# A change to a kernel

A Trainium2 kernel in raw Bass. Each change is traced through the code before it is run; then its result is given, and at the end why.

## The inputs

The reference program's inputs, by name, type and shape:

~~~text
x: float32 [100000, 64]
src: int32 [25000]
dst: int32 [25000]
edge_attr_32: float32 [25000, 32]
edge_weight: float32 [25000]
L0_gnn_W1: float32 [64, 128]
L0_gnn_b1: float32 [128]
L0_gnn_W2: float32 [128, 64]
L0_gnn_b2: float32 [64]
L1_gnn_W1: float32 [64, 128]
L1_gnn_b1: float32 [128]
L1_gnn_W2: float32 [128, 64]
L1_gnn_b2: float32 [64]
L2_gnn_W: float32 [64, 64]
L2_gnn_attn_l: float32 [64]
L2_gnn_attn_r: float32 [64]
L2_gnn_bias: float32 [64]
L3_gnn_mW1: float32 [160, 128]
L3_gnn_mb1: float32 [128]
L3_gnn_mW2: float32 [128, 64]
L3_gnn_mb2: float32 [64]
L3_gnn_uW1: float32 [128, 128]
L3_gnn_ub1: float32 [128]
L3_gnn_uW2: float32 [128, 64]
L3_gnn_ub2: float32 [64]
~~~

## The kernel

This version passes the check below. Parts that the changes do not touch are left out, as marked.

~~~python
from contextlib import ExitStack
import itertools
import concourse.bass as bass
from concourse import mybir
F32 = mybir.dt.float32
I32 = mybir.dt.int32
ALU = mybir.AluOpType
ACT = mybir.ActivationFunctionType
AX_X = mybir.AxisListType.X
N = 100000
E = 25000
D = 64
DE = 32
H = 128
R = 125
# ... lines 16 to 18 left out
TC = 4
CH = R * TC
# ... lines 21 to 39 left out
        self.sem, self.base = sem, base
class Run:
    def __init__(self, lo, hi, cols, down, rows, up, ups):
        self.lo, self.hi, self.cols, self.down, self.rows, self.up, self.ups = lo, hi, cols, down, rows, up, ups
# ... lines 44 to 90 left out
        sem, value = sem.sem, value + sem.base
    eng.wait_ge(sem, value)
def build(nc, t, out):
    ctx = ExitStack()
    with ctx:
# ... lines 96 to 121 left out
        w_top = [sb(f"w_top{s}", [128, H]) for s in range(3)]
        w_bot = [sb(f"w_bot{s}", [128, H]) for s in range(3)]
        w_dn = [sb(f"w_dn{s}", [H, 128]) for s in range(3)]
# ... lines 125 to 189 left out
        x_dn = sb("x_dn", [128, 128])
        g_out = sb("g_out", [128, 128])
# ... lines 192 to 210 left out
        l_in = [b[:, 0:CH] for b in x1_r_all[0:2] + x2_r_all[0:2]]
        l_up = [b[:, 0:CH] for b in x3_r_all[0:2] + x4_r_all]
        l_ea = [b[:, 0:CH] for b in h0_r_all + h2_r_all]
        m_r = [sb(f"m_r{i}", [R, TC * 128]) for i in range(2)]
        agg = [sb(f"agg{i}", [128, CH]) for i in range(2)]
        zx = [sb(f"zx{i}", [D + 2, CH]) for i in range(2)]
        lxT = [sb(f"lxT{i}", [128, CH]) for i in range(4)]
        lhid = [sb(f"lhid{i}", [128, CH]) for i in range(2)]
        lhid2 = [sb(f"lhid2{i}", [128, CH]) for i in range(2)]
        u_r = [sb(f"u_r{i}", [R, TC * 128]) for i in range(2)]
# ... lines 221 to 229 left out
        a_v, a_sq, a_w = u_r[0], u_r[1], l_a[2:4]
# ... lines 231 to 237 left out
        s_set = sem("sbuf_zeroed")
# ... lines 239 to 246 left out
        Cn = sems("chain", "rowsT xT up hid dn res resT h0 h0b h2 h2b sq ssum std rstd"
# ... lines 248 to 250 left out
        W1 = [t["L0_gnn_W1"], t["L1_gnn_W1"], t["L3_gnn_uW1"][0:D, :]]
        W2 = [t["L0_gnn_W2"], t["L1_gnn_W2"], t["L3_gnn_uW2"]]
        B1 = [t["L0_gnn_b1"], t["L1_gnn_b1"], t["L3_gnn_ub1"]]
        BR = [t["L0_gnn_b2"], t["L1_gnn_b2"], t["L2_gnn_bias"], t["L3_gnn_ub2"]]
        def column(ap):
            return ap.rearrange("(p a) -> p a", a=1)
        def everywhere(ap, p=128):
            return ap.rearrange("(a f) -> a f", a=1).to_broadcast([p, ap.shape[0]])
        weight_loads = []
        for s in range(3):
            weight_loads += [(w_top[s][0:D, :], W1[s]), (w_bot[s][D:128, :], W1[s]), (w_dn[s][:, 0:D], W2[s]),
                             (b_up[:, s:s + 1], column(B1[s]))]
        weight_loads += [(b_row[:, i, :], everywhere(BR[i])) for i in range(4)]
        weight_loads += [(gat_raw[0:D, :], t["L2_gnn_W"]), (gat_raw[D:128, :], t["L2_gnn_W"]),
                         (gat_att[0:D, :], everywhere(t["L2_gnn_attn_l"], D)),
                         (gat_att[D:128, :], everywhere(t["L2_gnn_attn_r"], D)),
                         (w_msg[:, :], t["L3_gnn_mW1"][0:128, :]), (w_edge[0:DE, :], t["L3_gnn_mW1"][128:160, :]),
                         (w_msg2[:, :], t["L3_gnn_mW2"]), (w_upd[0:D, :], t["L3_gnn_uW1"][D:128, :]),
                         (w_upd[D:128, :], t["L3_gnn_uW1"][0:D, :]),
                         (b_msg[:, :], column(t["L3_gnn_mb1"])), (b_msg2[:, :], column(t["L3_gnn_mb2"]))]
        ALL_W = 16 * len(weight_loads)
        dst2 = t["dst"].rearrange("(c j) -> c j", j=CH)
        edge_loads = [(dst_c[:, 1:CH + 1], dst2), (dst_c[1:NC, 0:1], dst2[0:NC - 1, CH - 1:CH]),
                      (dst_c[0:NC - 1, CH + 1:CH + 2], dst2[1:NC, 0:1]),
                      (ew_c[:, :], t["edge_weight"].rearrange("(c j) -> c j", j=CH)),
                      (src_i[:, :], t["src_by_tile"]), (dst_i[:, :], t["dst_by_tile"]),
                      (ew_t[:, :], t["edge_weight_by_tile"])]
        ALL_E = 16 * len(edge_loads)
        N_ONES = 4 + 4
        N_SET = 12
        SEQ = block_order()
        OWN = [Block(b, 0, own=True) for b in range(NI)]
        UNITS = unit_order(SEQ, OWN)
        DENSE = {a.b: a for a in SEQ if not a.iso}
        ISO = [a for a in SEQ if a.iso]
        TOTAL = len(UNITS)
        IN_MAIN = ISO[0].place[0]
        IN_A = ISO[-1].place[1] + 1
        IN_C = TOTAL - BESIDE_D - BESIDE_G
        assert OWN[-1].place[0] < IN_MAIN
        bank = [ctx.enter_context(nc.psum_tensor(f"bank{i}", [128, 512], F32)) for i in range(4)]
        pair = [ctx.enter_context(nc.psum_tensor(f"pair{i}", [128, 2, 512], F32)) for i in range(2)]
        MAIN = Run(0, IN_MAIN, bank[0], bank[1], [bank[2], bank[3]], pair, 2)
        BESIDE = [bank[1], bank[2], [pair[1][:, 0, :], pair[1][:, 1, :]], [pair[0], pair[0]], 1]
        WITH_A = Run(IN_MAIN, IN_A, *BESIDE)
        WITH_C = Run(IN_A, IN_C, *BESIDE)
        WITH_D = Run(IN_C, IN_C + BESIDE_D, *BESIDE)
        WITH_G = Run(WITH_D.hi, TOTAL, *BESIDE)
        def unit(run, n):
            return UNITS[n] if run.lo <= n < run.hi else None
        def turned(a):
            return a.stage != 0 or a.iso or a.own
        REAL = [a for a in UNITS if a]
        TURNED = list(itertools.accumulate(int(turned(a)) for a in REAL))
        SECOND = list(itertools.accumulate(int(a.stage == 1) for a in REAL))
        NORMED = list(itertools.accumulate(int(not a.own) for a in REAL))
        def normed_before(n):
            return sum(a is not None and not a.own for a in UNITS[:n])
        def normed(a):
# ... lines 310 to 335 left out
        def in_two(to, frm):
            if to.shape[0] != R:
                return [(to, frm)]
            return [(to[rows], frm[rows]) for rows in (slice(0, WIDE), slice(WIDE, R))]
        def half(buf):
            return buf[:, :].rearrange("p (k f) -> p k f", f=128)[:, :, 0:D]
# ... lines 342 to 359 left out
        def shared_slots(slot, chain, run, deepest, after=None, before=None):
# ... lines 361 to 391 left out
        LA = level_sems("msg msgT agg aggT t1 t2 sq ssum std rstd rows", twice=("agg",), total=NI)
        LB = level_sems("msg msgT agg aggT t1 t2 u xb b1 base uT ucol up hid dn rows")
        LC = level_sems("msg msgT agg aggT t1 t2 sq ssum std rstd rows")
        LD = level_sems("lky1 lky2 lkyT col zx zc")
        LE = level_sems("msg agg aggT den rden t1 t2 sq ssum std rstd rows")
        LG = level_sems("live srcT scol fill fillc up hid dn msg agg up2 hid2 dn2 t1 sq ssum std rstd rows")
        LD["c"], LD["ct"], LD["ca"] = sem("score_steps"), sem("score_transposes"), sem("score_exp")
        A_ld, A_st = in_turn("ld", 4, 64, NI), in_turn("st", 2, 32, NI)
        B_ld, B_ga, B_st = in_turn("ld", 4, 48), in_turn("ga", 4, 64), in_turn("st", 4, 32)
        B_bst = in_turn("bst", 4, 32)
        C_ld, C_ga, C_st = in_turn("ld", 4, 48), in_turn("ga", 4, 64), in_turn("st", 4, 32)
        D_ld, D_ga, D_st = in_turn("ld", 4, 32), in_turn("ga", 4, 64), in_turn("zst", 2, 16)
        G_ld, G_st = in_turn("ld", 4, 80), in_turn("st", 4, 32)
        M_ld, M_ga, M_sc = in_turn("ld", 4, 64), in_turn("ga", 4, 64), in_turn("sc", 2, 64)
        s_ones = sem("gat_ones_row")
        def all_stored(eng, st, k_total=NC):
            for r in range(len(st)):
                at_least(eng, st[r], 32 * len(range(r, k_total, len(st))))
        @block.sync
        def _(sp):
            sp.wait_ge(s_pad, 1)
            for dst, src in edge_loads:
                sp.dma_start(dst, src).then_inc(s_e, 16)
            x_by_part = t["x"].rearrange("(b p j) f -> b p j f", p=R, j=16)
            e_by_part = x_ext.rearrange("(b p j) f -> b p j f", p=R, j=16)
            def ext_load(b):
                for rows in (slice(0, WIDE), slice(WIDE, R)):
                    sp.dma_start(xr[b % 2][rows], x_by_part[b, rows]).then_inc([X["ld0"], X["ld1"]][b % 2], 16)
            for b in range(2):
                ext_load(b)
            sp.wait_ge(s_set, N_SET - 1)
            for dst, src in weight_loads:
                sp.dma_start(dst, src).then_inc(s_w, 16)
            def ext_step(b):
                sp.wait_ge(X["spread"], b + 1)
                if b + 2 < EXT:
                    ext_load(b + 2)
                for rows in (slice(0, WIDE), slice(WIDE, R)):
                    sp.dma_start(e_by_part[b, rows], xe[b % 2][rows]).then_inc([X["st0"], X["st1"]][b % 2], 16)
            for b in range(EXT_EARLY):
                ext_step(b)
            sp.wait_ge(s_c, C_DINV)
            sp.dma_start(dsq_d, one_c[:, :]).then_inc(s_rows, 16)
            sp.dma_start(keep_d, keep_c[:, :]).then_inc(s_rows, 16)
            sp.dma_start(on_d, on_c[:, :]).then_inc(s_rows, 16)
            dense_out = out.rearrange("(b p j) f -> b p (j f)", p=R, j=TB)
            out_sem = [Cn["out0"], Cn["out1"]]
            dsq_by_tile = dsq_d.rearrange("c j -> (c j)").rearrange("(b k s r) -> b s k r", k=TC, s=2, r=R)
            base_sem = [Cn["base0"], Cn["base1"]]
            s0_sem, s1_sem = [Cn["s0st0"], Cn["s0st1"]], [Cn["s1st0"], Cn["s1st1"]]
            asked = [0]
            def ask_for_columns(upto, end):
                while asked[0] < min(upto, TOTAL):
                    a = UNITS[asked[0]]
                    if a and a.own:
                        if a.b == 0:
                            sp.wait_ge(s_rows, 48)
                        if a.b >= 4:
                            sp.wait_ge(Cn["res"], OWN[a.b - 4].at[0] + 1)
                        for s in range(2):
                            frm = dsq_by_tile[a.b, s].unsqueeze(0).to_broadcast([D, TC, R])
                            to = own_dsq[a.b % 4][s * D:(s + 1) * D, :].rearrange("p (k r) -> p k r", r=R)
                            sp.dma_start(to, frm).then_inc(Cn[f"dsq{a.b % 4}"], 16)
# ... lines 455 to 461 left out
            def sp_chain(run):
                def slot(n):
                    ask_for_columns(n + 7, run.hi)
                    a = unit(run, n - 4)
                    if a and a.own:
                        sp.wait_ge(Cn["based"], a.b + 1)
                        for to, frm in in_two(blocks(base0_d)[a.b], n_view(own_base[a.b % 2][:, :])):
                            sp.dma_start(to, frm).then_inc(base_sem[a.b % 2], 16)
                    if a and a.stage == 0 and a.iso:
                        sp.wait_ge(Cn["rows"], normed(a))
                        for to, frm in in_two(blocks(t1_d[E:2 * E, :])[a.b], n_view(x1_r[a.r4][:, :])):
                            sp.dma_start(to, frm).then_inc(s0_sem[a.b % 2], 16)
                    if a and a.stage == 2:
                        sp.wait_ge(Cn["rows"], normed(a))
                        for rows in (slice(0, WIDE), slice(WIDE, R)):
                            sp.dma_start(dense_out[a.b][rows], x4_r[a.b % 2][rows, :]).then_inc(out_sem[a.b % 2], 16)
                    a = unit(run, n - 6)
                    if a and a.stage == 1 and a.iso:
                        sp.wait_ge(Cn["h2b"], a.b + 1)
                        for to, frm in in_two(blocks(t2_d[E:2 * E, :])[a.b], n_view(h2_r[a.b % 2][:, :])):
                            sp.dma_start(to, frm).then_inc(s1_sem[a.b % 2], 16)
                        sp.wait_ge(Cn["rows"], normed(a))
                        for to, frm in in_two(blocks(t3_d[E:2 * E, :])[a.b], n_view(x2_r[a.r3][:, :])):
                            sp.dma_start(to, frm).then_inc(s1_sem[a.b % 2], 16)
                        sp.wait_ge(Cn["rows2"], SECOND[a.n])
                        for to, frm in in_two(blocks(t4_d[E:2 * E, :])[a.b], n_view(x3_r[a.r3][:, :])):
                            sp.dma_start(to, frm).then_inc(s1_sem[a.b % 2], 16)
# ... lines 489 to 496 left out
            def ld_a(b):
                at_least(sp, LA["t2"], b - 3)
                for to, frm in in_two(n_view(a_base[b % 4]), blocks(base0_d)[b]):
                    sp.dma_start(to, frm).then_inc(A_ld[b % 4].sem, 16)
                for s in range(2):
                    sp.dma_start(l_k[b % 4][s * D:(s + 1) * D, :], bc(keep_d, 2 * b + s, D)).then_inc(A_ld[b % 4].sem, 16)
            def st_a(b):
                at_least(sp, LA["rows"], b + 1)
                for to, frm in in_two(blocks(t1_d[0:E, :])[b], n_view(a_rows[b % 2])):
                    sp.dma_start(to, frm).then_inc(A_st[b % 2].sem, 16)
# ... lines 507 to 525 left out
            def level(loads, ld, used, st, done, where, behind=0, run=None, late=0, also=None):
                def ld_chunk(k, q, first):
# ... lines 528 to 531 left out
                    for pair_ in pairs:
                        for to, frm in in_two(*pair_):
                            sp.dma_start(to, frm).then_inc(ld[q].sem, 16)
                def st_chunk(k, q):
                    at_least(sp, done, k + 1)
                    for to, frm in in_two(*where(k, q)):
                        sp.dma_start(to, frm).then_inc(st[q % len(st)].sem, 16)
                    if also is not None:
                        st2, done2, where2 = also
                        at_least(sp, done2, k + 1)
                        for to, frm in in_two(*where2(k, q)):
                            sp.dma_start(to, frm).then_inc(st2[q].sem, 16)
# ... lines 544 to 562 left out
            level(lambda k, q: [(v4(l_b[q][:, :]), chunks(base_d)[k]),
                                (l_k[q][0:D, :], bc(keep_d, k, D))],
                  C_ld, [LC["t2"]], C_st, LC["rows"], lambda k, q: (rows_of(t3_d)[k], v4(n_r[q][:, :])),
# ... lines 566 to 578 left out
            level(lambda k, q: [(l_z[q][0:D, :], z_d[k, 0:D, :]), (l_m[q][:, :], bc(ex_d, k, D + 1)),
# ... lines 580 to 582 left out
                  G_ld, [LE["agg"], LE["t2"]], G_st, LE["rows"], lambda k, q: (rows_of(t4_d)[k], v4(n_r[q][:, :])), behind=1,
                  run=WITH_G, late=1)
            all_stored(sp, G_st)
            def ld_m(k, q, first):
                c = mirror(k)
                if not first:
                    at_least(sp, LG["agg"], k - 3)
                for pair_ in [(half(l_a[q]), rows_of(t4_d)[c]), (l_k[q][:, :], bc(on_d, c, 128)),
                                (l_ea[q][0:DE, :], t["edge_attr_cols"].rearrange("f (c j) -> c f j", j=CH)[c])]:
                    for to, frm in in_two(*pair_):
                        sp.dma_start(to, frm).then_inc(M_ld[q].sem, 16)
# ... lines 594 to 596 left out
        def _(pool):
# ... lines 598 to 612 left out
            def pick(to, table, index, tile, bound):
                return g.indirect_dma_start(
                    out=to, out_offset=None, in_=table,
# ... lines 616 to 657 left out
            gather_level(t2_d, C_ga, LC["msg"])
            all_stored(pool, C_st)
            gather_level(t3_d, D_ga, LD["lky1"])
            def slot_g(at):
                k, q, h, p = at(0)
                at_least(pool, G_ld[q], h * 80 + 80)
                g.tensor_tensor(l_m[q][:, :], l_z[q][:, :], l_m[q][:, :], ALU.mult).then_inc(LE["msg"].sem, 1)
# ... lines 665 to 686 left out
        def _(pe):
            T = nc.tensor
            pe.wait_ge(s_pool0, 2)
            def turn(dst, src, rows, cols):
                return T.transpose(dst, src, ident[0:rows, 0:rows])
            def summaries(n, wait_sem, v, done):
                pe.wait_ge(wait_sem, v)
                turn(bank[3][0:n, 0:NC], edge_c[:, 0:n], NC, n)
                turn(bank[3][0:n, 64:64 + NC], edge_c[:, 2:2 + n], NC, n).then_inc(done, 1)
            summaries(2, s_c, C_SUM, s_ct)
            pe.wait_ge(s_c, C_CARRY)
            turn(bank[3][0:NC, 128:130], carry_r[0:2, 0:NC], 2, NC).then_inc(s_ct, 1)
# ... lines 699 to 701 left out
            for a, what in enumerate(order):
                for k in range(TC):
                    mm = turn(tile_order[a][0:R, k * NC:(k + 1) * NC], what[:, k * R:(k + 1) * R], NC, R)
                mm.then_inc(s_ct, 1)
            pe.wait_ge(s_c, C_INFO)
            pe.wait_ge(s_prep, PREP_TWO)
            for s in range(3):
                T.transpose(bank[s][:, 0:128], b_two[:, s, :], ident[:, :]).then_inc(s_bt, 1)
            pe.wait_ge(s_prep, PREP_ALL)
            def chain(run):
                def slot(n):
                    a = unit(run, n + 1)
                    if a and turned(a):
# ... lines 715 to 723 left out
                        for k in range(4):
                            if a.own:
                                mm = turn(run.cols[:, k * R:(k + 1) * R], g_all[a.b % 4][:, 128 * k:128 * k + 128], R, 128)
                            elif a.stage == 0:
                                for h in range(2):
                                    mm = T.matmul(run.cols[h * D:h * D + D, k * R:(k + 1) * R], xs_rows[a.b % 4][:, 2 * k + h, 0:D],
                                                  ident[0:R, 0:R], start=True, stop=True)
                            else:
                                rows_in = x1_r[a.r4] if a.stage == 1 else x3_r[a.r3]
                                mm = turn(run.cols[:, k * R:(k + 1) * R], rows_in[:, 128 * k:128 * k + 128], R, 128)
                        mm.then_inc(Cn["rowsT"], 1)
                    a = unit(run, n)
                    if a:
# ... lines 737 to 739 left out
                            pe.wait_ge([Cn["in0"], Cn["in1"], Cn["in2"]][a.b % 3], a.b // 3 * 16 + 16)
                        columns = columns_of(a)
                        at_least(pe, Cn["hid"], a.n + 1 - run.ups)
                        T.matmul(run.up[a.b2][:, 0, 0:CH], w_top[a.stage][0:D, :], columns[0:D, :], start=True, stop=True)
                        T.matmul(run.up[a.b2][:, 1, 0:CH], w_bot[a.stage][D:128, :], columns[D:128, :], start=True, stop=True)\
                         .then_inc(Cn["up"], 1)
                    a = unit(run, n - 2)
                    if a:
                        pe.wait_ge(Cn["res"], a.n + 1)
                        rows_bank_read(pe, a.n - 2)
                        for k in range(4):
                            to, from_ = run.rows[a.b2][0:R, 128 * k:128 * k + 128], rT[a.b2][:, k * R:(k + 1) * R]
                            if a.stage == 0:
                                mm = T.matmul(to, from_, cmat[:, :], start=True, stop=True)
                            else:
                                mm = turn(to, from_, 128, R)
                        mm.then_inc(Cn["resT"], 1)
                    a = unit(run, n - 1)
                    if a:
                        pe.wait_ge(Cn["hid"], a.n + 1)
                        at_least(pe, Cn["res"], a.n)
                        T.matmul(run.down[0:D, 0:CH], w_dn[a.stage][:, 0:D], hid[a.b2][:, 0, :], start=True, stop=True)
                        T.matmul(run.down[D:128, 0:CH], w_dn[a.stage][:, 0:D], hid[a.b2][:, 1, :], start=True, stop=True)\
                         .then_inc(Cn["dn"], 1)
                return slot
# ... lines 765 to 782 stand in the diff
                if c := behind(b, 1):
                    k, p, q = c
                    at_least(pe, LA["msg"], k + 1)
                    at_least(pe, LA["agg"], 2 * k)
                    tiles_to_cols(MT, m_r[p]).then_inc(LA["msgT"].sem, 1)
                if c := behind(b, 2):
                    k, p, q = c
                    at_least(pe, LA["agg"], 2 * k + 2)
                    at_least(pe, LA["t1"], k)
                    for i in range(TC):
                        mm = T.matmul(AT[0:R, i * 128:(i + 1) * 128], agg[p][:, i * R:(i + 1) * R], cmat[:, :],
                                      start=True, stop=True)
                    mm.then_inc(LA["aggT"].sem, 1)
            with_a = chain(WITH_A)
            for n in SLOTS_A:
                for b in blocks_due(n):
                    slot_a(b)
                with_a(n)
            for b in range(NI, NI + 5):
                slot_a(b)
            pe.wait_ge(Cn["rows"], normed_before(WITH_A.hi))
            at_least(pe, LA["rows"], NI)
            def slot_b(at):
                if c := at(3):
# ... lines 807 to 818 stand in the diff
                    at_least(pe, LB["t2"], k)
                    cols_to_tiles(AT, agg[p]).then_inc(LB["aggT"].sem, 1)
                if c := at(4):
                    k, q, h, p = c
                    at_least(pe, LB["hid"], k + 1)
                    at_least(pe, LB["rows"], k)
                    down_rows(OT, lhid[p], w_dn[1]).then_inc(LB["dn"].sem, 1)
                if c := at(3):
# ... lines 827 to 833 stand in the diff
                if c := at(1):
# ... lines 835 to 841 stand in the diff
                    at_least(pe, LC["agg"], k + 1)
                    at_least(pe, LC["t1"], k)
                    cols_to_tiles(AT, agg[p]).then_inc(LC["aggT"].sem, 1)
            shared_slots(slot_c, chain(WITH_C), WITH_C, 4, after_c)
            at_least(pe, LC["rows"], NC)
            def slot_d(at):
                if c := at(1):
                    k, q, h, p = c
                    at_least(pe, LD["lky2"], k + 1)
                    at_least(pe, LD["col"], k)
                    tiles_to_cols(MT, m_r[p]).then_inc(LD["lkyT"].sem, 1)
                if c := at(2):
                    k, q, h, p = c
                    at_least(pe, LD["col"], k + 1)
                    at_least(pe, LD["zc"], k)
                    T.matmul(AT[0:128, 0:CH], gat_w[:, :], lxT[p][:, :], start=True, stop=True).then_inc(LD["zx"].sem, 1)
            shared_slots(slot_d, chain(WITH_D), WITH_D, 4)
            pe.wait_ge(Cn["rows"], normed_before(WITH_D.hi))
            summaries(1, LD["c"], D_SUM1, LD["ct"])
            pe.wait_ge(LD["c"], D_CARRY1)
            turn(bank[3][0:NC, 128:129], carry_r[0:1, 1:NC + 1], 1, NC).then_inc(LD["ct"], 1)
            summaries(1, LD["c"], D_SUM2, LD["ct"])
            pe.wait_ge(LD["c"], D_CARRY2)
            turn(bank[3][0:NC, 128:129], carry_r[0:1, 0:NC], 1, NC).then_inc(LD["ct"], 1)
            pe.wait_ge(LD["c"], D_ROWS)
            def after_g(at):
                if c := at(1):
# ... lines 869 to 875 stand in the diff
            def slot_m(at):
                if c := at(1):
                    k, q, h, p = c
                    at_least(pe, LG["fill"], k + 1)
                    at_least(pe, LG["hid"], k)
                    T.matmul(HT[:, 0:CH], w_msg[:, :], l_in[q][:, :], start=True, stop=False)
                    T.matmul(HT[:, 0:CH], w_edge[:, :], l_ea[q][:, :], start=False, stop=True).then_inc(LG["up"].sem, 1)
                if c := at(2):
                    k, q, h, p = c
                    at_least(pe, LG["agg"], k + 1)
                    at_least(pe, LG["fillc"], k + 1)
                    at_least(pe, LG["hid2"], k)
                    T.matmul(HT2[:, 0:CH], w_upd[:, :], l_up[q][:, :], start=True, stop=True).then_inc(LG["up2"].sem, 1)
                if c := at(1):
                    k, q, h, p = c
                    at_least(pe, LG["hid"], k + 1)
                    at_least(pe, LG["msg"], k)
                    T.matmul(XT[0:D, 0:CH], w_msg2[:, :], lhid[p][:, :], start=True, stop=True).then_inc(LG["dn"].sem, 1)
                if c := at(2):
                    k, q, h, p = c
# ... lines 896 to 904 stand in the diff
                    at_least(pe, M_ga[q], h * 64 + 64)
                    at_least(pe, LG["live"], k + 1)
                    at_least(pe, LG["fill"], k)
                    tiles_to_cols(MT, g_row[q]).then_inc(LG["srcT"].sem, 1)
            pe.wait_ge(s_ones, N_ONES)
            lagged_slots(slot_m, 2)
        @block.scalar
        def _(act):
            A = nc.scalar
            def spread_rows(b):
                act.wait_ge(X["ld0"] if b % 2 == 0 else X["ld1"], 32 * (b // 2) + 32)
                at_least(act, X["st0"] if b % 2 == 0 else X["st1"], 32 * (b // 2))
                A.activation(xe[b % 2][:, :, 0:D], xr[b % 2], ACT.Copy).then_inc(X["spread"], 1)
            act.wait_ge(s_c, C_DD)
            A.activation(s3_c[:, :, :], s2_c[:, :, :], ACT.Sqrt).then_inc(s_ca, 1)
            act.wait_ge(X["zero"], 3)
            for b in range(EXT_EARLY):
                spread_rows(b)
            act.wait_ge(s_w, ALL_W)
            act.wait_ge(s_prep, PREP_ALL)
            def root(dst, src):
                return A.activation(dst, src, ACT.Sqrt, bias=eps[0:R, :], scale=1.0 / D)
            def chain(run):
                def slot(n):
                    a = unit(run, n + 1)
                    if a and turned(a):
# ... lines 931 to 944 left out
                    if a:
                        act.wait_ge(Cn["up"], a.n + 1)
                        at_least(act, Cn["dn"], a.n - 1)
                        A.activation(hid[a.b2][:, :, :], run.up[a.b2][:, :, 0:CH], ACT.Relu,
# ... lines 949 to 970 left out
            MT, XT, HT, OT, AT, UT = bank[0], bank[1], pair[0][:, 0, :], bank[2], bank[3], pair[0][:, 1, :]
# ... lines 972 to 990 left out
            def slot_b(at):
                if c := at(3):
                    k, q, h, p = c
                    at_least(act, LB["uT"], k + 1)
                    at_least(act, LB["up"], k - 1)
                    A.activation(lxT[p][0:D, :], UT[0:D, 0:CH], ACT.Copy).then_inc(LB["ucol"].sem, 1)
                if c := at(4):
# ... lines 998 to 1001 left out
                    A.activation(n_r[q][:, :].rearrange("p (k f) -> p k f", f=D),
                                 OT[0:R, :].rearrange("p (k f) -> p k f", f=128)[:, :, 0:D], ACT.Copy)\
                     .then_inc(LB["rows"].sem, 1)
                if c := at(3):
                    k, q, h, p = c
                    at_least(act, LB["up"], k + 1)
                    at_least(act, LB["dn"], k - 1)
                    A.activation(lhid[p][:, :], HT[:, 0:CH], ACT.Relu, bias=b_up[:, 1:2]).then_inc(LB["hid"].sem, 1)
# ... lines 1010 to 1012 left out
            def slot_c(at):
                if c := at(4):
                    k, q, h, p = c
                    at_least(act, LC["ssum"], k + 1)
                    at_least(act, LC["rstd"], k)
                    root(lsd[:, :], lss[:, :]).then_inc(LC["std"].sem, 1)
            def after_c(at):
                if c := at(3):
                    k, q, h, p = c
                    at_least(act, LC["t2"], k + 1)
                    at_least(act, LC["ssum"], k)
                    A.activation(lsq[:, :], w_rs[p][:, :], ACT.Square).then_inc(LC["sq"].sem, 1)
            shared_slots(slot_c, chain(WITH_C), WITH_C, 4, after_c)
            def slot_d(at):
                if c := at(1):
# ... lines 1028 to 1030 left out
                    A.activation(lxT[p][:, :], MT[:, 0:CH], ACT.Copy).then_inc(LD["col"].sem, 1)
                if c := at(2):
# ... lines 1033 to 1038 left out
                    A.activation(zx[p][:, :], AT[0:D + 2, 0:CH], ACT.Copy).then_inc(LD["zc"].sem, 1)
            at_least(act, LC["rows"], NC)
# ... lines 1041 to 1043 left out
            def slot_g(at):
                if c := at(3):
                    k, q, h, p = c
                    at_least(act, LE["ssum"], k + 1)
                    at_least(act, LE["rstd"], k)
                    root(lsd[:, :], lss[:, :]).then_inc(LE["std"].sem, 1)
            def after_g(at):
                if c := at(2):
                    k, q, h, p = c
                    at_least(act, LE["t2"], k + 1)
                    at_least(act, LE["ssum"], k)
                    A.activation(lsq[:, :], w_rs[p][:, :], ACT.Square).then_inc(LE["sq"].sem, 1)
            shared_slots(slot_g, chain(WITH_G), WITH_G, 3, after_g)
            def slot_m(at):
                if c := at(1):
# ... lines 1059 to 1061 left out
                    A.activation(l_up[q][D:128, :], l_in[q][D:128, :], ACT.Copy).then_inc(LG["fillc"].sem, 1)
                    at_least(act, LG["up"], k + 1)
                    at_least(act, LG["dn"], k - 1)
                    A.activation(lhid[p][:, :], HT[:, 0:CH], ACT.Relu, bias=b_msg[:, :]).then_inc(LG["hid"].sem, 1)
                if c := at(2):
# ... lines 1067 to 1069 left out
                    A.activation(lhid2[p][:, :], HT2[:, 0:CH], ACT.Relu, bias=b_up[:, 2:3]).then_inc(LG["hid2"].sem, 1)
                if c := at(1):
                    k, q, h, p = c
                    at_least(act, LG["dn"], k + 1)
                    at_least(act, LG["agg"], k - 3)
# ... lines 1075 to 1080 left out
                if c := at(0):
# ... lines 1082 to 1084 left out
                    A.activation(l_in[q][0:D, :], MT[0:D, 0:CH], ACT.Copy).then_inc(LG["scol"].sem, 1)
                if c := at(2):
                    k, q, h, p = c
                    at_least(act, LG["ssum"], k + 1)
                    at_least(act, LG["rstd"], k)
                    root(lsd[:, :], lss[:, :]).then_inc(LG["std"].sem, 1)
            at_least(act, LE["rows"], NC)
            lagged_slots(slot_m, 2)
        @block.vector
        def _(dve):
            V = nc.vector
            c = [0, 0]
            def step(ins):
                c[0] += 1
                ins.then_inc(s_c, 1)
                dve.wait_ge(s_c, c[0])
            def prep(ins):
                c[1] += 1
                ins.then_inc(s_prep, 1)
                dve.wait_ge(s_prep, c[1])
            V.memset(dst_c[:, :], -1).then_inc(s_pad, 1)
            V.memset(wide[:, 32 * D:32 * (D + XW)], 0.0).then_inc(X["zero"], 1)
            dve.wait_ge(X["zero"], 1)
            for i in range(2):
                V.memset(xe[i][:, :, D + 1:D + 3], 1.0).then_inc(X["zero"], 1)
            zeroed = [w_top[s] for s in range(3)] + [w_bot[s] for s in range(3)] + [w_dn[s] for s in range(3)] \
                + [gat_w, w_edge]
            for w in zeroed:
                V.memset(w[:, :], 0.0).then_inc(s_set, 1)
            V.memset(eps[:, :], EPS).then_inc(s_set, 1)
            dve.wait_ge(s_e, ALL_E)
            V.memset(one_c[:, :], 1.0).then_inc(s_c, 1)
            c[0] += 1
            step(V.tensor_copy(dstf_c[:, :], dst_c[:, :]))
            V.tensor_tensor(keep_c[:, :], dstf_c[:, 0:CH], dstf_c[:, 1:CH + 1], ALU.is_equal).then_inc(s_c, 1)
            V.tensor_tensor(on_c[:, :], dstf_c[:, 1:CH + 1], dstf_c[:, 2:CH + 2], ALU.is_equal).then_inc(s_c, 1)
            c[0] += 2
            dve.wait_ge(s_c, c[0])
            assert c[0] == C_ROWS
            step(V.tensor_scalar(last_c[:, :], on_c[:, :], -1.0, 1.0, ALU.mult, ALU.add))
            V.tensor_tensor_scan(s1_c[:, 0, :], keep_c[:, :], one_c[:, :], 0.0, ALU.mult, ALU.add).then_inc(s_c, 1)
            V.tensor_tensor_scan(s1_c[:, 1, :], keep_c[:, :], ew_c[:, :], 0.0, ALU.mult, ALU.add).then_inc(s_c, 1)
            V.tensor_reduce(edge_c[:, 0:1], keep_c[:, :], AX_X, ALU.min).then_inc(s_c, 1)
            V.tensor_reduce(edge_c[:, 1:2], keep_c[:, :], AX_X, ALU.min).then_inc(s_c, 1)
            c[0] += 4
            dve.wait_ge(s_c, c[0])
            step(V.tensor_copy(edge_c[:, 2:4], s1_c[:, :, CH - 1]))
            assert c[0] == C_SUM
            dve.wait_ge(s_ct, 1)
            step(V.tensor_copy(top[:, :, 0:NC], bank[3][0:2, 0:128].rearrange("p (a b) -> p a b", a=2)[:, :, 0:NC]))
            step(V.memset(carry_r[:, :], 0.0))
            step(V.tensor_tensor_scan(carry_r[0:2, 1:NC + 1], top[:, 0, 0:NC], top[:, 1, 0:NC], 0.0, ALU.mult, ALU.add))
            assert c[0] == C_CARRY
            dve.wait_ge(s_ct, 2)
            step(V.tensor_copy(carry_c[:, :], bank[3][0:NC, 128:130]))
            V.tensor_tensor_scan(s1_c[:, 0, :], keep_c[:, :], one_c[:, :], carry_c[:, 0:1], ALU.mult, ALU.add).then_inc(s_c, 1)
            V.tensor_tensor_scan(s1_c[:, 1, :], keep_c[:, :], ew_c[:, :], carry_c[:, 1:2], ALU.mult, ALU.add).then_inc(s_c, 1)
            c[0] += 2
            dve.wait_ge(s_c, c[0])
# ... lines 1144 to 1176 left out
            def centre(view, n, width, m):
                prep(V.tensor_reduce(m, view, AX_X, ALU.add))
                prep(V.tensor_scalar(m, m, -1.0 / width, None, ALU.mult))
                prep(V.tensor_tensor(view, view, m.unsqueeze(2).to_broadcast([128, n, width]), ALU.add))
            centre(b_row[:, :, :], 4, D, mean6[:, 0:4])
            for s in range(3):
                centre(w_dn[s][:, 0:D].unsqueeze(1), 1, D, mean6[:, 4 + s:5 + s])
            prep(V.memset(cmat[:, :], 0.0))
            for half_of in (slice(0, D), slice(D, 128)):
# ... lines 1186 to 1188 left out
            prep(V.memset(g_out[:, :], 0.0))
            prep(V.tensor_copy(g_out[0:D + 1, 0:D + 1], ident[0:D + 1, 0:D + 1]))
            prep(V.tensor_copy(g_out[D:D + 1, 0:D], b_row[D:D + 1, 2, :]))
            prep(V.memset(x_dn[:, :], 0.0))
            prep(V.tensor_copy(x_dn[D:128, 0:D], ident[D:128, D:128]))
# ... lines 1194 to 1207 left out
            def chain(run):
# ... lines 1209 to 1229 left out
                def rest(n):
# ... lines 1231 to 1254 left out
                    if a and not a.own:
# ... lines 1256 to 1266 left out
                        dst = [x1_r[a.r4], x2_r[a.r3], x4_r[a.b % 2]][a.stage]
                        V.tensor_tensor(n_view(dst[:, :]), n_view(run.rows[a.b2][0:R, :]), spread(rs[:, :], TB), ALU.mult)\
# ... lines 1269 to 1305 left out
            def scan(S, k, q, data, width, name_done, first, msg_sem):
                at_least(dve, msg_sem, k + 1)
                init = 0.0 if first else agg[(q - 1) % 2][0:width, CH - 1:CH]
                V.tensor_tensor_scan(agg[q % 2][0:width, :], l_k[q][0:width, :], data, init,
                                     ALU.mult, ALU.add).then_inc(name_done.sem, 1)
            MT, XT, OT, AT = bank[0], bank[1], bank[2], bank[3]
            OTv = OT[0:R, :].rearrange("p (k f) -> p k f", f=128)[:, :, 0:D]
            ATv = AT[0:R, :].rearrange("p (k f) -> p k f", f=128)[:, :, 0:D]
# ... lines 1314 to 1319 left out
            def slot_a(b):
                if c := behind(b, 3):
                    k, p, q = c
                    at_least(dve, LA["t2"], k)
                    at_least(dve, LA["aggT"], k + 1)
                    V.tensor_tensor(by_half(a_v[:, :]), by_tile(AT[0:R, :]), block_scalar(d0_t[:, k * TB:(k + 1) * TB]), ALU.mult)\
# ... lines 1326 to 1336 left out
                if c := behind(b, 0):
# ... lines 1338 to 1340 left out
                    at_least(dve, LA["msgT"], k - 1)
                    V.tensor_tensor(by_tile(m_r[p][:, :]), by_half(h0_r[p][:, :]),
# ... lines 1343 to 1347 left out
                if c := behind(b, 1):
                    k, p, q = c
                    at_least(dve, A_ld[q], (k // 4 + 1) * 64)
                    at_least(dve, LA["aggT"], k - 1)
                    at_least(dve, LA["msgT"], k + 1)
                    at_least(dve, LA["agg"], 2 * k)
                    init = 0.0 if k == 0 else agg[(k - 1) % 2][D:128, CH - 1:CH]
                    V.tensor_tensor_scan(agg[p][0:D, :], l_k[q][0:D, :], MT[0:D, 0:CH], init, ALU.mult, ALU.add)\
                     .then_inc(LA["agg"].sem, 1)
                    at_least(dve, LA["agg"], 2 * k + 1)
                    V.tensor_tensor_scan(agg[p][D:128, :], l_k[q][D:128, :], MT[D:128, 0:CH], agg[p][0:D, CH - 1:CH],
                                         ALU.mult, ALU.add).then_inc(LA["agg"].sem, 1)
# ... lines 1360 to 1375 left out
            def slot_b(at):
                if c := at(1):
                    k, q, h, p = c
                    at_least(dve, B_ld[q], h * 48 + 48)
                    at_least(dve, LB["aggT"], k - 1)
                    scan(LB, k, q, MT[0:D, 0:CH], D, LB["agg"], isinstance(k, int) and k == 0, LB["msgT"])
# ... lines 1382 to 1396 left out
                if c := at(2):
                    k, q, h, p = c
                    at_least(dve, LB["t1"], k + 1)
                    at_least(dve, LB["aggT"], k + 1)
# ... lines 1401 to 1403 left out
                if c := at(0):
                    k, q, h, p = c
                    at_least(dve, B_ga[q], h * 64 + 64)
                    at_least(dve, LB["msgT"], k - 1)
                    V.tensor_tensor(half(m_r[p]), half(g_row[q]), tile_scalar(w1_t, k), ALU.mult)\
                     .then_inc(LB["msg"].sem, 1)
                if c := at(2):
                    k, q, h, p = c
                    at_least(dve, LB["t2"], k + 1)
                    at_least(dve, LB["uT"], k - 1)
                    V.tensor_tensor(half(u_r[p]), v4(v_r[:, :]), tile_scalar(d1_t, k), ALU.mult).then_inc(LB["u"].sem, 1)
# ... lines 1415 to 1418 left out
            def slot_c(at):
                if c := at(3):
                    k, q, h, p = c
                    at_least(dve, LC["t2"], k)
                    at_least(dve, LC["aggT"], k + 1)
                    V.tensor_tensor(v4(v_r[:, :]), ATv, tile_scalar(d1_t, k), ALU.mult).then_inc(LC["t1"].sem, 1)
                if c := at(4):
                    k, q, h, p = c
                    at_least(dve, LC["sq"], k + 1)
                    V.tensor_reduce(lss[:, :], v4(lsq[:, :]), AX_X, ALU.add).then_inc(LC["ssum"].sem, 1)
                if c := at(3):
                    k, q, h, p = c
                    at_least(dve, LC["t1"], k + 1)
                    at_least(dve, C_ld[q], h * 48 + 48)
                    at_least(dve, LC["rows"], k - 1)
                    V.tensor_tensor(w_rs[p][:, :], v_r[:, :], l_b[q][:, :], ALU.add).then_inc(LC["t2"].sem, 1)
                if c := at(0):
                    k, q, h, p = c
                    at_least(dve, C_ga[q], h * 64 + 64)
                    at_least(dve, LC["msgT"], k - 1)
                    V.tensor_tensor(half(m_r[p]), half(g_row[q]), tile_scalar(w1_t, k), ALU.mult)\
                     .then_inc(LC["msg"].sem, 1)
                if c := at(4):
                    k, q, h, p = c
                    at_least(dve, LC["std"], k + 1)
                    V.reciprocal(lrs[:, :], lsd[:, :]).then_inc(LC["rstd"].sem, 1)
                if c := at(1):
                    k, q, h, p = c
                    at_least(dve, C_ld[q], h * 48 + 48)
                    at_least(dve, LC["aggT"], k - 1)
                    scan(LC, k, q, MT[0:D, 0:CH], D, LC["agg"], isinstance(k, int) and k == 0, LC["msgT"])
                if c := at(4):
                    k, q, h, p = c
                    at_least(dve, LC["rstd"], k + 1)
                    at_least(dve, C_st[q], h * 32)
                    V.tensor_tensor(v4(n_r[q][:, :]), v4(w_rs[p][:, :]), spread(lrs[:, :], TC), ALU.mult)\
                     .then_inc(LC["rows"].sem, 1)
            first, rest = chain(WITH_C)[1:]
            shared_slots(slot_c, rest, WITH_C, 4, before=first)
            at_least(dve, LC["rows"], NC)
            def slot_d(at):
                if c := at(0):
                    k, q, h, p = c
                    mv = m_r[p][:, :].rearrange("p (k f) -> p k f", f=128)
# ... lines 1463 to 1476 left out
            for buf in l_z:
                V.memset(buf[D:D + 1, :], 1.0).then_inc(s_ones, 1)
# ... lines 1479 to 1481 left out
            for buf in l_ea:
                V.memset(buf[:, :], 0.0).then_inc(s_ones, 1)
# ... lines 1484 to 1524 left out
            AT65 = AT[0:R, :].rearrange("p (k f) -> p k f", f=128)
            def slot_g(at):
                if c := at(2):
                    k, q, h, p = c
                    at_least(dve, LE["aggT"], k + 1)
                    at_least(dve, LE["t1"], k)
                    V.tensor_scalar(lden[:, :], AT65[:, :, D], 1e-30, None, ALU.max).then_inc(LE["den"].sem, 1)
                if c := at(3):
                    k, q, h, p = c
                    at_least(dve, LE["sq"], k + 1)
                    V.tensor_reduce(lss[:, :], v4(lsq[:, :]), AX_X, ALU.add).then_inc(LE["ssum"].sem, 1)
                if c := at(2):
                    k, q, h, p = c
                    at_least(dve, LE["den"], k + 1)
                    V.reciprocal(lrden[:, :], lden[:, :]).then_inc(LE["rden"].sem, 1)
                if c := at(2):
                    k, q, h, p = c
                    at_least(dve, LE["rden"], k + 1)
                    at_least(dve, LE["t2"], k)
                    V.tensor_tensor(v4(v_r[:, :]), AT65[:, :, 0:D], spread(lrden[:, :], TC), ALU.mult).then_inc(LE["t1"].sem, 1)
                if c := at(0):
                    k, q, h, p = c
                    at_least(dve, LE["aggT"], k - 1)
                    at_least(dve, LE["msg"], k + 1)
                    at_least(dve, G_ld[q], h * 80 + 80)
                    init = 0.0 if isinstance(k, int) and k == 0 else agg[(q - 1) % 2][0:D + 1, CH - 1:CH]
                    at_least(dve, LE["agg"], k)
                    V.tensor_tensor_scan(agg[q % 2][0:D + 1, :], l_k[q][0:D + 1, :], l_m[q][:, :], init,
                                         ALU.mult, ALU.add).then_inc(LE["agg"].sem, 1)
                if c := at(3):
                    k, q, h, p = c
                    at_least(dve, LE["std"], k + 1)
                    V.reciprocal(lrs[:, :], lsd[:, :]).then_inc(LE["rstd"].sem, 1)
                if c := at(2):
                    k, q, h, p = c
                    at_least(dve, LE["t1"], k + 1)
                    at_least(dve, LE["rows"], k - 1)
                    V.tensor_tensor(w_rs[p][:, :], v_r[:, :], l_b[q][:, :], ALU.add).then_inc(LE["t2"].sem, 1)
                if c := at(3):
                    k, q, h, p = c
                    at_least(dve, LE["rstd"], k + 1)
                    at_least(dve, G_st[q], h * 32)
                    V.tensor_tensor(v4(n_r[q][:, :]), v4(w_rs[p][:, :]), spread(lrs[:, :], TC), ALU.mult)\
                     .then_inc(LE["rows"].sem, 1)
            first, rest = chain(WITH_G)[1:]
            shared_slots(slot_g, rest, WITH_G, 3, before=first)
            at_least(dve, LE["rows"], NC)
            def slot_m(at):
# ... lines 1573 to 1579 left out
                if c := at(1):
                    k, q, h, p = c
                    at_least(dve, LG["msg"], k + 1)
                    at_least(dve, LG["agg"], k)
                    at_least(dve, LG["up2"], k - 3)
                    init = 0.0 if isinstance(k, int) and k == 0 else l_up[(q - 1) % 4][0:D, 0:1]
                    V.tensor_tensor_scan(l_up[q][0:D, ::-1], l_k[q][0:D, ::-1], l_m[q][0:D, ::-1], init,
                                         ALU.mult, ALU.add).then_inc(LG["agg"].sem, 1)
# ... lines 1588 to 1594 left out
                if c := at(0):
# ... lines 1596 to 1598 left out
                    init = 0.0 if isinstance(k, int) and k == 0 else l_in[(q - 1) % 4][D:128, 0:1]
                    V.tensor_tensor_scan(l_in[q][D:128, ::-1], l_k[q][D:128, ::-1], MT[D:128, 0:CH][:, ::-1], init,
# ... lines 1601 to 1623 left out
_INS = ["x", "dst", "edge_weight",
# ... lines 1625 to 1627 left out
def kernel(**inputs):
# ... lines 1629 to 1633 left out
    for n, name in (("src", "src_by_tile"), ("dst", "dst_by_tile"), ("edge_weight", "edge_weight_by_tile")):
        given[name] = _np.asarray(inputs[n]).reshape(NT, R).T
    given["x_cols"] = given["x"].reshape(NB, R, TC, 2, D).transpose(0, 3, 4, 2, 1).reshape(NB, 128, CH)
    given["edge_attr_cols"] = _np.asarray(inputs["edge_attr_32"]).T
# ... lines 1638 to 1647 left out
~~~

## The check

Each version is built for the chip and then run in the instruction-level simulator with its race detector on. The run must end, and the outputs must be finite and agree with the reference within bounds. A version can fail by a data race, a semaphore race, a deadlock, NaN or inf, wrong values, a read of memory that it has not written, or a refusal by the build. The simulator fills memory that was never written with NaN and refuses most reads of bytes that still belong to an earlier tile.

## Change 1, to the kernel above

~~~diff
--- before.py
+++ after.py
@@ -765,18 +765,17 @@
             main_slots(chain(MAIN))
             MT, XT, HT, OT, AT, UT = bank[0], bank[1], pair[0][:, 0, :], bank[2], bank[3], pair[0][:, 1, :]
             HT2 = pair[1][:, 0, :]
-            def tiles_to_cols(dst, src, width=128):
+            def tiles_to_cols(dst, src):
                 for k in range(TC):
-                    mm = turn(dst[0:width, k * R:(k + 1) * R], src[:, k * 128:k * 128 + width], R, width)
+                    mm = turn(dst[:, k * R:(k + 1) * R], src[:, k * 128:(k + 1) * 128], R, 128)
                 return mm
             def cols_to_tiles(dst, src):
                 for k in range(TC):
-                    mm = turn(dst[0:R, k * 128:k * 128 + D], src[0:D, k * R:(k + 1) * R], D, R)
+                    mm = turn(dst[0:R, k * 128:(k + 1) * 128], src[:, k * R:(k + 1) * R], 128, R)
                 return mm
-            def down_rows(dst, h, w, depth=128, width=D):
+            def down_rows(dst, h, w):
                 for k in range(TC):
-                    mm = T.matmul(dst[0:R, 128 * k:128 * k + width], h[0:depth, k * R:(k + 1) * R], w[0:depth, 0:width],
-                                  start=True, stop=True)
+                    mm = T.matmul(dst[0:R, 128 * k:128 * k + 128], h[:, k * R:(k + 1) * R], w[:, :], start=True, stop=True)
                 return mm
             pe.wait_ge(Cn["rows"], normed_before(MAIN.hi))
             def slot_a(b):
@@ -807,12 +806,12 @@
                     k, q, h, p = c
                     at_least(pe, LB["u"], k + 1)
                     at_least(pe, LB["ucol"], k)
-                    tiles_to_cols(UT, u_r[p], D).then_inc(LB["uT"].sem, 1)
+                    tiles_to_cols(UT, u_r[p]).then_inc(LB["uT"].sem, 1)
                 if c := at(1):
                     k, q, h, p = c
                     at_least(pe, LB["msg"], k + 1)
                     at_least(pe, LB["agg"], k)
-                    tiles_to_cols(MT, m_r[p], D).then_inc(LB["msgT"].sem, 1)
+                    tiles_to_cols(MT, m_r[p]).then_inc(LB["msgT"].sem, 1)
                 if c := at(2):
                     k, q, h, p = c
                     at_least(pe, LB["agg"], k + 1)
@@ -827,7 +826,7 @@
                     k, q, h, p = c
                     at_least(pe, LB["ucol"], k + 1)
                     at_least(pe, LB["hid"], k)
-                    T.matmul(HT[:, 0:CH], w_top[1][0:D, :], lxT[p][0:D, :], start=True, stop=True).then_inc(LB["up"].sem, 1)
+                    T.matmul(HT[:, 0:CH], w_top[1][:, :], lxT[p][:, :], start=True, stop=True).then_inc(LB["up"].sem, 1)
             lagged_slots(slot_b, 5)
             at_least(pe, LB["rows"], NC)
             def slot_c(at):
@@ -835,7 +834,7 @@
                     k, q, h, p = c
                     at_least(pe, LC["msg"], k + 1)
                     at_least(pe, LC["agg"], k)
-                    tiles_to_cols(MT, m_r[p], D).then_inc(LC["msgT"].sem, 1)
+                    tiles_to_cols(MT, m_r[p]).then_inc(LC["msgT"].sem, 1)
             def after_c(at):
                 if c := at(2):
                     k, q, h, p = c
@@ -869,7 +868,7 @@
                     k, q, h, p = c
                     at_least(pe, LE["agg"], k + 1)
                     at_least(pe, LE["t1"], k)
-                    down_rows(AT, agg[p], g_out, D + 1, D + 1).then_inc(LE["aggT"].sem, 1)
+                    down_rows(AT, agg[p], g_out).then_inc(LE["aggT"].sem, 1)
             shared_slots(lambda at: None, chain(WITH_G), WITH_G, 3, after_g)
             pe.wait_ge(Cn["rows"], NORMED[-1])
             at_least(pe, LE["rows"], NC)
@@ -896,9 +895,9 @@
                     at_least(pe, LG["hid2"], k + 1)
                     at_least(pe, LG["t1"], k)
                     for i in range(TC):
-                        to, tile = OT[0:R, 128 * i:128 * i + D], slice(i * R, (i + 1) * R)
-                        T.matmul(to, lhid2[p][:, tile], w_dn[2][:, 0:D], start=True, stop=False)
-                        mm = T.matmul(to, l_in[q][:, tile], x_dn[:, 0:D], start=False, stop=True)
+                        to, tile = OT[0:R, 128 * i:128 * i + 128], slice(i * R, (i + 1) * R)
+                        T.matmul(to, lhid2[p][:, tile], w_dn[2][:, :], start=True, stop=False)
+                        mm = T.matmul(to, l_in[q][:, tile], x_dn[:, :], start=False, stop=True)
                     mm.then_inc(LG["dn2"].sem, 1)
                 if c := at(0):
                     k, q, h, p = c
~~~

### Trace

1. Hunks in order.
 - `tiles_to_cols` loses `width` and always turns 128 columns.
 - `cols_to_tiles` reads 128 rows of `src` and writes 128 columns per tile, instead of D = 64 of each.
 - `down_rows` loses `depth` and `width`. It contracts over 128 rows and writes 128 columns.
 - slot_b: the `UT`/`u_r[p]` and `MT`/`m_r[p]` turns go from 64 to 128 wide.
 - slot_b: the `HT` matmul takes all of `w_top[1]` and `lxT[p]` instead of rows 0:D.
 - slot_c: the `MT`/`m_r[p]` turn goes to 128.
 - after_g: `down_rows(AT, agg[p], g_out)` goes from depth and width 65 to 128.
 - slot_m: `OT` slices, `w_dn[2]` and `x_dn` go from 64 to 128 columns.
 - No semaphore, wait or increment changes.

2. Signatures. The callers of `tiles_to_cols` are slot_a `(MT, m_r[p])`, slot_b twice, slot_c, slot_d `(MT, m_r[p])` and slot_m `(MT, g_row[q])`. None passes a third argument now. `cols_to_tiles(AT, agg[p])` stands in B and C with two arguments. `down_rows` gets three arguments in B (`OT, lhid[p], w_dn[1]`) and in G. No call breaks.

3. Shapes and banks. In `tiles_to_cols`, k = 0 writes dst[:, 0:125] from src[:, 0:128] (125 x 128, identity R = 125). k = 3 writes columns 375:500 from 384:512. `m_r` and `u_r` are [R, 512], so 512 is the exact end. In `cols_to_tiles`, k = 3 writes dst[0:125, 384:512], which ends at 2048 bytes, one bank. Its source is [128, 125], with identity 128, which `ident[:, :]` already serves elsewhere. `down_rows` and slot_m at k = 3 also end at column 512. `g_out`, `x_dn` and `w_dn` are all 128 x 128. Each matmul stays in one bank and in fp32, so the operands are legal.

4. Are columns 64:128 of each 128-block of `m_r` written before B? B writes only `half(m_r[p])`. Level A writes `by_tile(m_r[p][:, :])` from `by_half(h0_r[p])`, the whole row, for both parities. PE itself turned all 128 columns in slot_a, and passed `at_least(pe, LA["rows"], NI)` before B. The bytes are finite, and ordered because A's message write is waited for through `LA["msg"]`. For b = 0 of level B, the upper half of `MT` becomes old level A data, and the scan reads `MT[0:D, 0:CH]` only.

5. Does the wider `MT` write race? PE writes partitions 64:128 of bank[0] after `LB["agg"] >= k`. At k = 0 the last reader of `MT[D:128]` is A's second scan, which precedes `LA["rows"] = NI`. At k = 5, `agg >= 5` means the scan of chunk 4 has finished with the bank. In C the units alongside use `BESIDE`: bank[1], bank[2], pair[1], pair[0]. Bank[0] and bank[3] are outside that list, so the new quadrants meet no other user. Which `m_r` writer could touch the upper columns while C reads them? D's slot 0 builds a view on `m_r`, but DVE reaches it after `at_least(dve, LC["rows"], NC)`.

6. `u_r`. The line `a_v, a_sq, a_w = u_r[0], u_r[1], l_a[2:4]` gives both buffers to level A. `by_half(a_v[:, :])` receives all of `by_tile(AT[0:R, :])`, hence 512 columns in `u_r[0]`. `u_r[1]` holds the squares; their writer is in a left-out part. A norm over both halves needs squares of the full `a_w`, which makes 512 columns likely. Those writes precede `LA["rows"]`. In B only `half(u_r[p])` is rewritten. `UT` is pair[0][:, 1, :], reused after `at_least(pe, LB["ucol"], k)`. ACT reads `UT[0:D]` under `LB["uT"]`. The other half of the bank has no reader, and the wait covers the whole bank.

7. `agg` in B and C. The scans write `agg[q % 2][0:width]` with width D. The new read takes rows 64:128. Level A filled these: `agg[p][D:128, :]` for both p, counted by `LA["agg"]`, on which PE waited at 2k + 2. At the start of B both halves are written and finite. Tiles in `AT` then carry old values in columns 64:128 of each block. Readers use `ATv`, which is `[:, :, 0:D]`. A transpose puts each upper row of the source into its own upper column, so it adds nothing to the lower columns. That closes values. A repeated scan does not touch the upper rows, so no write there is concurrent.

8. The `HT` matmul. `w_top[1]` is in `zeroed`, memset over [128, H], and `w_top[s][0:D, :]` is loaded after `s_set` reaches N_SET - 1 = 11, the number of memsets in the list. Rows 64:128 are therefore zero for all of B. The sum is unchanged if `lxT[p][D:128]` is written and finite. Who writes them? ACT in B writes `lxT[p][0:D, :]` only. The full write `A.activation(lxT[p][:, :], MT[:, 0:CH], ACT.Copy)` is in D, which is later. So an earlier writer is needed, under another name.

9. Candidates for step 8. `lxT` has four buffers of [128, CH], while B and D index it by p, the parity used for the two-deep `m_r`, `lhid` and `zx`. Two of four would be idle unless they serve an earlier phase. `own_dsq[a.b % 4][s * D:(s + 1) * D, :]` needs exactly four buffers of 128 x CH, with both halves DMA-filled in MAIN, and its declaration is not among the printed lines. Names such as `l_in`, `l_up` and `a_v` show that buffers are reused this way. If `own_dsq` is `lxT`, blocks 0 and 1 fill rows 64:128 of p = 0 and 1, and `OWN[-1].place[0] < IN_MAIN` puts this before A. PE's `Cn["res"]` waits follow DVE's use of it. The deciding line is left out, so the alias is inferred from shape and count and is not proved.

10. Order for that read. B runs through `lagged_slots`, without chain units. The upper rows of `lxT` are next written in D by ACT, after `LC["rows"]` reached NC, long after PE's B matmuls. ACT's rewrite of rows 0:D for k + 2 follows `LB["up"] >= k + 1` by `at_least(act, LB["up"], k - 1)` evaluated at k + 2. It does not touch the upper rows in any case.

11. `down_rows` in B. `w_dn[1]` is memset over 128 columns, then 0:D is loaded and centred, so columns 64:128 of each `OT` block are zero. ACT reads `[:, :, 0:D]`. Depth stays 128.

12. after_g. `agg[p]` rows 65:128 still hold level A data, and row 64 is written by the G scan over `[0:D + 1]`. `g_out` is memset to 0.0, then gets identity in 0:65 and the bias in row 64, so rows 65:128 are zero. Finite times zero changes nothing. `AT65` is read at columns 0:D and D; column 64 is still the denominator. Bank[3] is used by `summaries` only before `D_ROWS`.

13. slot_m. Per i there is one start matmul, then one with start=False on the same 128 columns, before the next i. By the Trainium skill's PSUM page, `first_mm` clears a whole bank's bits in the quadrants that the matmul writes. The group of tile i is already complete when tile i + 1 clears them. `x_dn` is memset before its D:128 identity is written, so the extra columns are zero. All rows of `l_in[q]` were already read.

14. Weighing. Stale but finite upper halves meet zero weights or unread columns everywhere, and existing waits cover the wider banks. The riskiest new access is `lxT[p][D:128]` in B. It is harmless if the earlier use in step 9 holds, and otherwise it is an unwritten read or NaN. Full-size zeroed `w_top`, `w_dn`, `x_dn` and `g_out` fit full-width matmuls, and the four-deep `lxT` points to an earlier full write. The forecast is a pass, with that one reservation.

Verdict before the run: it passes the check (chance of passing: 77 in 100).

### Result

The version read memory that it had not written, or went out of bounds.

~~~text
RuntimeError: Attempt to read data for sbuf tensor lxT0 (id: 124) accessed memory that's partially uninitialized
~~~

## Trying a fix

Step 8 names the read: `lxT0` is `lxT[0]`, and level B fills only rows 0:64 before the widened `HT` matmul takes all 128. Step 9's inferred earlier writer does not cover it. The repair is to keep that matmul to written rows; `w_top[1]` is zero below row 64 anyway.

~~~diff
--- before.py
+++ after.py
@@ -827,5 +827,5 @@
                     at_least(pe, LB["ucol"], k + 1)
                     at_least(pe, LB["hid"], k)
-                    T.matmul(HT[:, 0:CH], w_top[1][:, :], lxT[p][:, :], start=True, stop=True).then_inc(LB["up"].sem, 1)
+                    T.matmul(HT[:, 0:CH], w_top[1][0:D, :], lxT[p][0:D, :], start=True, stop=True).then_inc(LB["up"].sem, 1)
             lagged_slots(slot_b, 5)
             at_least(pe, LB["rows"], NC)
~~~

The matmul again reads only the rows that `LB["ucol"]` covers, and no other printed wide read touches `lxT` before D writes it whole. No count or allocation changes. The remaining risk is a second unwritten half hidden by the early stop, chiefly `u_r[1]`, whose level A writer is left out but is likely full width. The wide reads of `m_r`, `agg`, `g_out` and `x_dn` meet full-width writes that are printed, so a pass is expected. Chance of passing: 90 in 100.

The patched version passed the check.

The pass confirms that the read of the unwritten upper half of `lxT` was the fault, and that no second one lay behind it in the simulator; the patched version was not run on a chip. The patch cures the fault and adds no order. It gives up one part of the change, the full-width `HT` matmul of level B. The forecast's worry over `u_r[1]` rested on a left-out writer; its wide turn passed.

## Why change 1 failed

The rule comes from the stated check: a plain matmul may not read bytes that nothing has written, even if the other operand is zero there. Before the change the slice `lxT[p][0:D, :]` protected the matmul, since it matched what ScalarE had written. On a chip, finite leftovers in the upper half would add nothing to `HT`, while a NaN or inf pattern would spoil it.

The trace in hindsight. Step 8 reached the right place and asked for an earlier writer. Step 9 then argued the fault away. It assumed that `own_dsq` is `lxT`, because both come in fours and both are 128 by CH, and it counted an idle pair of buffers as evidence of an earlier full write. A matching shape is not a write, and the result contradicts the assumption for `lxT0`: an alias filled by `to = own_dsq[a.b % 4][s * D:(s + 1) * D, :]` for s = 0 and 1 would have left no unwritten half.

The printed code gave a firmer reading: under the name `lxT`, the first full write stands in level D. Step 14 named this access as the riskiest, then let full-size zeroed weights and the four-deep `lxT` decide for a pass. Zero weights protect the sum only from finite data and do not make the read legal.

To carry over. When a matmul operand is widened from a half to all partitions, find a write of the added rows under that buffer's own name or a printed alias before the first read; zero weights on the other operand do not replace it.
